# A change to a kernel

A Trainium2 kernel in raw Bass. Each change is traced through the code before it is run; then its result is given, and at the end why.

## The inputs

The reference program's inputs, by name, type and shape:

~~~text
x: float32 [1024, 512]
src: int32 [17408]
dst: int32 [17408]
L0_gnn_W: float32 [512, 512]
L0_gnn_b: float32 [512]
L0_gnn_diffusion_weights: float32 [4]
L0_ffn_Wg: float32 [512, 64]
L0_ffn_bg: float32 [64]
L0_ffn_W1: float32 [64, 512, 256]
L0_ffn_b1: float32 [64, 256]
L0_ffn_W2: float32 [64, 256, 512]
L0_ffn_b2: float32 [64, 512]
L0_ffn_gamma: float32 [512]
L0_ffn_beta: float32 [512]
L1_gnn_W1: float32 [512, 1024]
L1_gnn_att_src1: float32 [8, 128]
L1_gnn_att_dst1: float32 [8, 128]
L1_gnn_b1: float32 [1024]
L1_gnn_W2: float32 [1024, 512]
L1_gnn_att_src2: float32 [8, 64]
L1_gnn_att_dst2: float32 [8, 64]
L1_gnn_b2: float32 [512]
L1_ffn_Wr: float32 [512, 8]
L1_ffn_br: float32 [8]
L1_ffn_W1: float32 [8, 512, 256]
L1_ffn_b1: float32 [8, 256]
L1_ffn_W2: float32 [8, 256, 512]
L1_ffn_b2: float32 [8, 512]
~~~

## The kernel

This version passes the check below. Parts that the changes do not touch are left out, as marked.

~~~python
from contextlib import ExitStack
import concourse.bass as bass
from concourse import mybir
ALU = mybir.AluOpType
ACT = mybir.ActivationFunctionType
F32 = mybir.dt.float32
F32R = mybir.dt.float32r
BF16 = mybir.dt.bfloat16
F16 = mybir.dt.float16
I32 = mybir.dt.int32
U32 = mybir.dt.uint32
X = mybir.AxisListType.X
RMAX = bass.bass_isa.ReduceOp.max
P = 128
KIB = 1024
NEG = -1.0e30
LN_EPS = 1e-5
NEG_SLOPE = 0.2
def build(nc, ins, out):
    x_d, src_d, dst_d = ins["x"], ins["src"], ins["dst"]
    N, D = x_d.shape
    E = src_d.shape[0]
    NT = N // P
    KD = D // P
# ... lines 25 to 29 left out
    HEADS, CH1 = ins["L1_gnn_att_src1"].shape
    CH2 = ins["L1_gnn_att_src2"].shape[1]
    F1 = HEADS * CH1
    KF = F1 // P
    EC = 4
    EP = EC * P
    EQ = E // EP
    assert E % EP == 0 and EQ <= P and N == 8 * P
    ctx = ExitStack()
    with ctx:
        used = []
        def sem(name):
            used.append(nc.alloc_semaphore(name))
            return used[-1]
# ... lines 44 to 49 left out
        def place(name, shape, dt, at):
            return nc.alloc_sbuf_tensor_at(name, shape, dt, offset=BASE + at)
# ... lines 52 to 54 left out
        PS = ctx.enter_context(nc.psum_tensor("PS", [P, 8, 512], F32))
# ... lines 56 to 58 left out
        CT = place("CT", [P, NT, N], F32, 48 * KIB)
        mask = place("mask", [P, NT, N], BF16, 80 * KIB)
        iota = place("iota", [P, N], F16, 96 * KIB)
        ident = place("ident", [P, P], F32, 98 * KIB)
        onesb = place("onesb", [P, P], BF16, 98 * KIB + 512)
        before = place("before", [P, P], BF16, 98 * KIB + 768)
        zerob = place("zerob", [P, 512], BF16, 99 * KIB)
# ... lines 66 to 83 left out
        def bcast(v, n):
            return v.rearrange("(o n) -> o n", o=1).to_broadcast([P, n])
# ... lines 86 to 99 left out
                    def link(ins):
                        n[0] += 1
                        ins.then_inc(s_chain, 1)
                        dve.wait_ge(s_chain, n[0])
# ... lines 104 to 122 left out
                def _(act):
                    act.wait_ge(s_stat, 1)
                    act.activation(sq[:], ve[:], ACT.Sqrt).then_inc(s_sqrt, 1)
                    for t in range(NT):
                        act.wait_ge(s_turned, t + 1)
                        act.copy(xT[:, :, t * P:(t + 1) * P],
                                 PS[:, t % 2, :].rearrange("p (k n) -> p k n", k=KD)).then_inc(s_moved, 1)
# ... lines 130 to 157 left out
        rows = place("rows", [1, 6, NT], F32, 206 * KIB + 256)
# ... lines 159 to 167 left out
        with nc.Block() as block:
            @block.sync
            def _(sp):
                sp.dma_start(dstq[:], dst_d.rearrange("(q e) -> q e", e=EP)).then_inc(s_in_e, 16)
                sp.dma_start(srcq[:], src_d.rearrange("(q e) -> q e", e=EP)).then_inc(s_in_e, 16)
                sp.dma_start(x[:], x_d.rearrange("(t p) d -> p t d", p=P)).then_inc(s_in_x, 16)
                sp.dma_start(W0[:], ins["L0_gnn_W"].rearrange("(k p) n -> p k n", p=P)).then_inc(s_in_w, 16)
                sp.dma_start(b0[:], bcast(ins["L0_gnn_b"], D)).then_inc(s_in_w, 16)
                sp.dma_start(wdiff[:], bcast(ins["L0_gnn_diffusion_weights"], STEPS + 1)).then_inc(s_in_w, 16)
# ... lines 177 to 179 left out
                def link(ins):
                    n[0] += 1
                    ins.then_inc(s_chp, 1)
                    pool.wait_ge(s_chp, n[0])
# ... lines 184 to 204 left out
            def _(dve):
                n = [0]
                def link(ins):
                    n[0] += 1
                    ins.then_inc(s_chain, 1)
                    dve.wait_ge(s_chain, n[0])
# ... lines 211 to 240 left out
                for t in range(NT):
                    first = dve.value_load(rowi[0:1, 0, t:t + 1], min_val=0, max_val=NT * EQ)
# ... lines 243 to 285 left out
            def _(pe):
# ... lines 287 to 296 left out
                for t in range(NT):
                    first = pe.value_load(rowi[0:1, 0, t:t + 1], min_val=0, max_val=NT * EQ)
# ... lines 299 to 331 left out
        s_sum, s_cur, s_hi, s_lo, s_acc = (sem("gnn_" + k) for k in ("sum", "cur", "hi", "lo", "acc"))
        s_chain = sem("gnn_chain")
        s_one, s_ln, s_none, s_log = (sem("gnn_" + k) for k in ("one", "ln", "none", "log"))
# ... lines 335 to 387 left out
                def link(ins):
                    n_link[0] += 1
                    ins.then_inc(s_chain, 1)
                    dve.wait_ge(s_chain, n_link[0])
# ... lines 392 to 421 left out
        def routing(name, X0, K, logits_w, bias_d, b2_d, flat, NB, xs, xln, xT, sb, prefetch):
            s_w, s_log, s_logm, s_exp, s_pick = (sem(f"{name}_{k}") for k in ("w", "logits", "moved", "exp", "pick"))
# ... lines 424 to 430 left out
            first, more, off, offo, nbi = sb["first"], sb["more"], sb["off"], sb["offo"], sb["nbi"]
# ... lines 432 to 437 left out
            with nc.Block() as block:
# ... lines 439 to 489 left out
                def _(dve):
                    n = [0]
                    def link(ins):
                        n[0] += 1
                        ins.then_inc(s_chain, 1)
                        dve.wait_ge(s_chain, n[0])
# ... lines 496 to 518 left out
                    last = dve.tensor_tensor(M[:].rearrange("p t k e -> p (t k) e"),
# ... lines 520 to 555 left out
                    if K > 1:
# ... lines 557 to 562 left out
                        for t in range(NT):
                            last = dve.scalar_tensor_tensor(sw[:, t, :], M[:, t, 1, :], top[:, t, 1:2], sw[:, t, :],
# ... lines 565 to 571 left out
                    rows = cnt if flat else more
# ... lines 573 to 596 left out
        def router_buffers(tag, X0, K, NB, flat, at, scratch=None):
# ... lines 598 to 610 left out
            for group in (names, passing):
                if group is passing:
                    made["end"] = at
                    at = at if scratch is None else scratch
# ... lines 615 to 650 left out
        def wait(eng, s, v):
            if not isinstance(v, int) or v > 0:
                eng.wait_ge(s, v)
# ... lines 654 to 666 left out
        def attention_vectors(pool):
# ... lines 668 to 672 left out
            def fetch(i):
                W_d, _, _, _, k, c = parts[i]
# ... lines 675 to 704 left out
        def experts(tag, blocks, table, W1_d, W2_d, b1_d, xs, ys, rows, loop, s_w, fetched, owner=None,
# ... lines 706 to 721 left out
            s_t, s_tm, s_h, s_hm, s_y, s_ym = (sem(tag + "_" + k) for k in ("t", "tm", "h", "hm", "y", "ym"))
            s_hh, s_hl, s_wh, s_wl = (sem(f"{tag}_{k}") for k in ("hh", "hl", "wh", "wl"))
            s_b1, s_b1t, s_b1m = (sem(tag + "_" + k) for k in ("b1", "b1t", "b1m"))
# ... lines 725 to 728 left out
            with nc.Block() as block:
                @block.gpsimd
                def _(pool):
                    pool.memset(xg[HALF:P, :, :], 0.0).then_inc(s_clear, 1)
                    pool.wait_ge(s_clear, 1)
                    if beside is not None:
                        beside(pool)
                @block.sync
                def _(sp):
                    sp.dma_start(b1s[0:NX, :], b1_d).then_inc(s_b1, 16)
                    def body(e, g, j, last):
                        wait(sp, s_y, e - 3)
                        row = first_row(sp, table, e, rows)
                        load_rows(sp, e, row, j)
                        if not fetched or not isinstance(e, int) or e >= 4:
                            load_weights(sp, W1_d, W2_d, expert(sp, e), j, s_w)
                    sp.wait_ge(s_clear, 1)
                    loop(sp, body)
                @block.tensor
                def _(pe):
# ... lines 749 to 778 left out
                    def body(e, g, j, last):
                        if not last:
                            turn(e + 1, g + 1 if j == 3 else g, (j + 1) % 4)
                        hidden(e, g, j)
                        if not (isinstance(e, int) and e == 0):
                            output(e - 1, (j + 3) % 4)
# ... lines 785 to 787 left out
                def _(act):
# ... lines 789 to 791 left out
                    def body(e, g, j, last):
# ... lines 793 to 795 left out
                        for c in range(HC):
                            a = act.activation(hT[:, j % 2, c, :], PS[:, 2 + j % 2, c * P:(c + 1) * P], ACT.Relu,
                                               bias=b1T[:, c, col])
# ... lines 799 to 805 left out
                    def upper(e, g, j):
                        act.wait_ge(s_w[j], (g + 1) * 32)
                        wait(act, s_y, e - 1)
                        act.copy(w2h[:, j % 2, :, :], w2r[:, j, :, :]).then_inc(s_wh, 1)
                    def store(e, j):
# ... lines 811 to 813 left out
                        wait(act, s_ys, 16 * (e + 1))
                        act.dma_start(ys[bass.ds(row, P), :], yo[:, j, :]).then_inc(s_ys, 16)
# ... lines 816 to 821 left out
                def _(dve):
                    def turned(e, j):
                        dve.wait_ge(s_t, e + 1)
                        wait(dve, s_h, e - 1)
                        dve.tensor_copy(xgT[:, j % 2, :, :].rearrange("p k n -> p (k n)"), PS[:, j % 2, :]
                                        ).then_inc(s_tm, 1)
                    def moved(e, g, j):
                        dve.wait_ge(s_y, e + 1)
                        wait(dve, s_ys, 16 * (e - 2))
                        dve.tensor_copy(yo[:, j, :], PS[:, 4 + j % 2, :]).then_inc(s_ym, 1)
# ... lines 832 to 837 left out
                    def body(e, g, j, last):
# ... lines 839 to 855 left out
        s_next, s_w, s_xg, s_ys = (sem("x1_" + k) for k in ("next", "w", "xg", "ys"))
        s_t, s_tm, s_h, s_hm, s_y, s_ym = (sem("x1_" + k) for k in ("t", "tm", "h", "hm", "y", "ym"))
        with nc.Block() as block:
            def each(eng, body):
                more = eng.value_load(owni[0:1, NO0:NO0 + 1], min_val=0, max_val=NO0)
                with eng.If(more > 0):
                    with eng.Fori(0, more) as j:
                        eng.wait_ge(s_next, j + 1)
                        body(j)
            @block.sync
            def _(sp):
                def body(j):
                    e = sp.value_load(owni[0:1, bass.ds(j, 1)], min_val=0, max_val=NX0 - 1)
                    row = first_row(sp, starti, j, N * TOPK)
                    sp.dma_start(xg[:, 0, :], xs_dram[0][bass.ds(row, P), :]).then_inc(s_xg, 16)
# ... lines 871 to 875 left out
                    sp.dma_start(ys_dram[0][bass.ds(row, P), :], yo[:, 0, :]).then_inc(s_ys, 16)
# ... lines 877 to 881 left out
            def _(pe):
                def body(j):
# ... lines 884 to 889 left out
                    for c in range(HC):
                        for k in range(KD):
                            mm = pe.matmul(PS[:, 2, c * P:(c + 1) * P], w1r[:, 0, k, c * P:(c + 1) * P],
                                           xgT[:, 0, k, :], start=(k == 0), stop=(k == KD - 1))
                    mm.then_inc(s_h, 1)
                    pe.wait_ge(s_hm, j + 1)
# ... lines 896 to 899 left out
                each(pe, body)
            @block.scalar
            def _(act):
                def body(j):
                    e = act.value_load(owni[0:1, bass.ds(j, 1)], min_val=0, max_val=NX0 - 1)
                    act.wait_ge(s_h, j + 1)
                    for c in range(HC):
                        a = act.activation(hT[:, 0, c, :], PS[:, 2, c * P:(c + 1) * P], ACT.Relu,
                                           bias=b1T[:, c, bass.ds(e, 1)])
                    a.then_inc(s_hm, 1)
                each(act, body)
            @block.vector
            def _(dve):
                def body(j):
                    dve.wait_ge(s_t, j + 1)
                    dve.tensor_copy(xgT[:, 0, :, :].rearrange("p k n -> p (k n)"), PS[:, 0, :]).then_inc(s_tm, 1)
                    dve.wait_ge(s_y, j + 1)
                    dve.tensor_copy(yo[:, 0, :], PS[:, 4, :]).then_inc(s_ym, 1)
                each(dve, body)
# ... lines 919 to 924 left out
        s_yb, s_gb = [sem(f"c0_yb{j}") for j in range(4)], sem("c0_gb")
        s_bias, s_sum, s_stat, s_sqrt, s_chain = (sem("c0_" + k) for k in ("bias", "sum", "stat", "sqrt", "chain"))
        s_scale, s_norm, s_beta, s_scaled = (sem("c0_" + k) for k in ("scale", "norm", "beta", "scaled"))
        with nc.Block() as block:
            @block.sync
            def _(sp):
                sp.dma_start(gamma[:], bcast(ins["L0_ffn_gamma"], D)).then_inc(s_gb, 16)
                sp.dma_start(beta[:], bcast(ins["L0_ffn_beta"], D)).then_inc(s_gb, 16)
            @block.gpsimd
            def _(pool):
                for t in range(NT):
                    if t >= 4:
                        pool.wait_ge(s_sum, t - 3)
                    for k in range(TOPK):
                        pool.indirect_dma_start(yb[:, t % 4, k, :], None, ys_dram[0][0:N * TOPK, :], bass.IndirectOffsetOnAxis(
# ... lines 940 to 944 left out
            def _(pe):
                for t in range(NT):
                    if t >= 4:
                        pe.wait_ge(s_sum, t - 3)
                    pe.matmul(PS[:, t % 4, :], r0["swT"][:, t * P:(t + 1) * P], r0["b2s"][:], start=True,
                              stop=True).then_inc(s_bias, 1)
            @block.scalar
            def _(act):
                act.wait_ge(s_stat, 1)
                act.activation(sq[:], ve[:], ACT.Sqrt).then_inc(s_sqrt, 1)
                act.wait_ge(s_scale, 1)
                for t in range(NT):
                    act.activation(o0[:, t, :], o0[:, t, :], ACT.Identity, bias=shift[:, t:t + 1],
                                   scale=rs[:, t:t + 1]).then_inc(s_norm, 1)
            @block.vector
            def _(dve):
                n = [0]
                def link(ins):
                    n[0] += 1
                    ins.then_inc(s_chain, 1)
                    dve.wait_ge(s_chain, n[0])
                top = r0["top"]
                for t in range(NT):
# ... lines 968 to 970 left out
                    link(dve.scalar_tensor_tensor(o0[:, t, :], yb[:, t % 4, 0, :], top[:, t, 0:1], o0[:, t, :],
                                                  ALU.mult, ALU.add))
                    dve.scalar_tensor_tensor(o0[:, t, :], yb[:, t % 4, 1, :], top[:, t, 1:2], o0[:, t, :],
                                             ALU.mult, ALU.add).then_inc(s_sum, 1)
                    dve.wait_ge(s_sum, t + 1)
# ... lines 976 to 980 left out
                link(dve.reciprocal(tq[:], sq[:]))
                link(dve.tensor_tensor(tq[:], tq[:], ve[:], ALU.mult))
                link(dve.tensor_tensor(tq[:], tq[:], sq[:], ALU.add))
                link(dve.tensor_scalar(tq[:], tq[:], 0.5, None, ALU.mult))
                link(dve.reciprocal(rs[:], tq[:]))
                dve.scalar_tensor_tensor(shift[:], mv[:, :, 0], -1.0, rs[:], ALU.mult, ALU.mult).then_inc(s_scale, 1)
                dve.wait_ge(s_gb, 32)
                dve.wait_ge(s_beta, NT)
                for t in range(NT + 1):
                    if t < NT:
                        dve.wait_ge(s_norm, t + 1)
                        dve.tensor_tensor(o0[:, t, :], o0[:, t, :], gamma[:], ALU.mult).then_inc(s_scaled, 1)
                    if t:
# ... lines 994 to 1000 stand in the diff
        b1T2 = place("b1T2", [P, HEADS], F32, 97 * KIB + 512)
        dn = place("dn", [P, 12], F32, 97 * KIB + 544)
        rd = place("rd", [P, 12], F32, 97 * KIB + 608)
        spare = place("spare", [P, HEADS], F32, 97 * KIB + 672)
# ... lines 1005 to 1055 stand in the diff
                    for half in range(2):
                        sp.dma_start(W[:, :, half * FH:(half + 1) * FH], W_d.rearrange(
                            "(k p) n -> p k n", p=P)[:, :, half * FH:(half + 1) * FH]).then_inc(s_w[half], 16)
                    if not final:
                        with nc.allow_non_contiguous_dma(reason="one value per head and partition"):
                            sp.dma_start(b1T2[:], bias_d.rearrange("(h c) -> c h", c=CH)).then_inc(s_bias, 16)
# ... lines 1062 to 1239 stand in the diff
                        n = 2 * HEADS
                        for t in range(NT):
                            n += 2
                            link(dve.tensor_tensor(zo[:, t, :], zo[:, t, :], bias[:], ALU.add), n - 1)
                            link(dve.tensor_reduce(dn[:, 0:1], zo[:, t, :], X, ALU.max), n)
                            dve.tensor_scalar(nmt[:, t:t + 1], dn[:, 0:1], -1.0, None, ALU.mult).then_inc(s_z, 1)
                            dve.wait_ge(s_z, t + 1)
                        dve.wait_ge(s_ln, 1)
                        link(dve.tensor_tensor(ve[:], ve[:], nmt[:], ALU.subtract), n + 1)
                        for t in range(NT):
                            last = dve.scalar_tensor_tensor(x[:, t, :], zo[:, t, :], ve[:, t:t + 1], x[:, t, :],
                                                            ALU.subtract, ALU.add)
                        link(last, n + 2)
                @block.tensor
                def _(pe):
                    for half in range(2):
                        for k in range(KI):
                            mm = pe.matmul(PS[0:2 * HEADS, 4 + half, :], v[:, k, :], xT[:, k, half * 512:(half + 1) * 512],
                                           start=(k == 0), stop=(k == KI - 1))
# ... lines 1259 to 1331 stand in the diff
        W1t = place("W1t", [P, KD, F1], F32, 16 * KIB)
        phase()
        attend("a1", KD, CH1, xT, W1t, ins["L1_gnn_W1"], v1, h1, ins["L1_gnn_b1"], a_dram[0], q_dram[0], False)
        h2 = place("h2", [P, NT, HEADS, CH2 + 1], F32, 112 * KIB)
        W2t = place("W2t", [P, KF, HEADS * CH2], F32, 129 * KIB)
        phase()
        attend("a2", KF, CH2, x2T, W2t, ins["L1_gnn_W2"], v2, h2, ins["L1_gnn_b2"], a_dram[1], q_dram[1], True)
        xln3 = place("xln3", [P, NT, D], F32, 48 * KIB)
        xT3 = place("xT3", [P, KD, N], F32, 64 * KIB)
        r1 = router_buffers("r1", NX1, 1, NB1, True, 176 * KIB)
        assert r1["end"] <= ARENA
        phase()
        layernorm("ln3", x, xln3, xT3)
        phase()
        routing("rt1", NX1, 1, ins["L1_ffn_Wr"], ins["L1_ffn_br"], ins["L1_ffn_b2"], True, NB1,
                xs_dram[1], xln3, xT3, r1, lambda sp: None)
        def straight(eng, body):
            for n in range(NB1):
                body(n, n // 4, n % 4, n == NB1 - 1)
        phase()
        experts("x2", NB1, r1["starti"], ins["L1_ffn_W1"], ins["L1_ffn_W2"], ins["L1_ffn_b1"], xs_dram[1],
                ys_dram[1], N, straight, s_w1, False, r1["owni"])
        zb = place("zb", [P, NT, D], F32, 130 * KIB)
        phase()
        s_zb, s_bias, s_sum, s_add, s_out = [sem(f"f_zb{t}") for t in range(NT)], sem("f_bias"), sem("f_sum"), sem("f_add"), sem("f_out")
        with nc.Block() as block:
            @block.sync
            def _(sp):
                for t in range(NT):
                    sp.wait_ge(s_add, t + 1)
                    sp.dma_start(out[t * P:(t + 1) * P, :], x[:, t, :]).then_inc(s_out, 16)
                sp.wait_ge(s_out, 16 * NT)
            @block.gpsimd
            def _(pool):
                for t in range(NT):
                    pool.indirect_dma_start(zb[:, t, :], None, ys_dram[1][0:N, :],
                                            bass.IndirectOffsetOnAxis(r1["posi"][:, t, 0:1], 0)).then_inc(s_zb[t], 16)
            @block.tensor
            def _(pe):
                for t in range(NT):
                    pe.matmul(PS[:, t, :], r1["swT"][:, t * P:(t + 1) * P], r1["b2s"][:], start=True, stop=True
                              ).then_inc(s_bias, 1)
            @block.vector
            def _(dve):
                for t in range(NT):
                    dve.wait_ge(s_zb[t], 16)
                    dve.wait_ge(s_bias, t + 1)
                    dve.tensor_tensor(zb[:, t, :], zb[:, t, :], PS[:, t, :], ALU.add).then_inc(s_sum, 1)
                    dve.wait_ge(s_sum, t + 1)
                    dve.scalar_tensor_tensor(x[:, t, :], zb[:, t, :], r1["gate"][:, t:t + 1], x[:, t, :],
                                             ALU.mult, ALU.add).then_inc(s_add, 1)
_NAMES = ["x", "src", "dst", "L0_gnn_W", "L0_gnn_b", "L0_gnn_diffusion_weights", "L0_ffn_Wg", "L0_ffn_bg",
# ... lines 1384 to 1400 left out
~~~

## The check

Each version is built for the chip and then run in the instruction-level simulator with its race detector on. The run must end, and the outputs must be finite and agree with the reference within bounds. A version can fail by a data race, a semaphore race, a deadlock, NaN or inf, wrong values, a read of memory that it has not written, or a refusal by the build. The simulator fills memory that was never written with NaN and refuses most reads of bytes that still belong to an earlier tile.

## Change 1, to the kernel above

~~~diff
--- before.py
+++ after.py
@@ -994,7 +994,6 @@
                         dve.wait_ge(s_scaled, t)
                         last = dve.tensor_tensor(x[:, t - 1, :], x[:, t - 1, :], o0[:, t - 1, :], ALU.add)
                 link(last)
-        RING = 8
         x2T = place("x2T", [P, KF, N], F32, 16 * KIB)
         ab = place("ab", [P, NT, 2 * HEADS], F32, 96 * KIB + 768)
         as02 = place("as02", [P, NT, HEADS], F32, 97 * KIB + 256)
@@ -1005,51 +1004,42 @@
         mrow = place("mrow", [P, 2, NT], F32, 97 * KIB + 704)
         zx = place("zx", [P, NT], F32, 97 * KIB + 768)
         q4 = place("q4", [P, 2, NT], F32, 97 * KIB + 800)
-        asb = place("asb", [P, N], F32, 102 * KIB)
+        RING = 6
+        PR = 4
+        aTs = place("aTs", [2 * HEADS, N], F32, 102 * KIB)
         masked = place("masked", [P, N], F32, 106 * KIB)
         am = place("am", [P, RING, N], F32, 145 * KIB)
-        aTs = place("aTs", [2 * HEADS, N], F32, 173 * KIB)
-        PT = place("PT", [P, 2, N], F32, 177 * KIB)
+        PT = place("PT", [P, PR, N], F32, 169 * KIB)
         adb = place("adb", [P, 2, N], F32, 185 * KIB)
         qb = place("qb", [P, 2, N], F32, 193 * KIB)
         o1 = place("o1", [P, 9, CH1], F32, 201 * KIB)
+        def wide(first_bank):
+            return PS[:, first_bank:first_bank + 2, :].rearrange("p a n -> p (a n)")
         def attend(tag, KI, CH, xT, W, W_d, v, h, bias_d, adr, qdr, final):
             F = HEADS * CH
             FH = F // 2
             PER = min(512 // (CH + 1), 4)
             NBK = -(-NT // PER)
             SLOPE = 1 / NEG_SLOPE
-            MAXED = {1: (0, 1), 2: (2, 3), 3: (4,), 4: (5,), 5: (6,), 6: (7,)}
-            H_UNITS = tuple(range(NT)) if final else (0, 2, 3, 5, 7, 8, 10, 12)
+            PAIRS = HEADS * NT
+            RELU, ASB = wide(4), wide(6)
+            H_AFTER = {(0, 1): 0, (0, 3): 1, (0, 5): 2, (1, 1): 3, (1, 5): 4, (2, 1): 5, (2, 5): 6, (3, 1): 7}
+            H_MOVED = {(0, 4): 0, (0, 6): 1, (1, 0): 2, (1, 4): 3, (2, 0): 4, (2, 4): 5, (3, 0): 6, (3, 4): 7}
+            MAXED = {2: (0,), 3: (1,), 4: (2,), 5: (3,), 6: (4,), 7: (5, 6)}
+            def h_before(hd, s):
+                return sum(at < (hd, s) for at in H_AFTER)
             if final:
                 bias = place(tag + "_bias", [P, F], F32, 133 * KIB)
                 zo = place(tag + "_zo", [P, NT, F], F32, 16 * KIB)
                 zt = place(tag + "_zt", [P, 2, F], F32, 135 * KIB)
-                hs = place(tag + "_hs", [P, 2, NT, CH + 1], F32, 201 * KIB)
-                oT = place(tag + "_oT", [CH + 1, N], F32, 129 * KIB)
+                oT = place(tag + "_oT", [CH + 1, N], F32, 201 * KIB)
             s_in, s_w = [sem(f"{tag}_rows{j}") for j in range(2)], [sem(f"{tag}_w{j}") for j in range(2)]
             s_a, s_am, s_row, s_b, s_bm, s_h, s_hm, s_ones, s_as, s_max, s_q, s_qc, s_qrow = (
                 sem(f"{tag}_{k}") for k in ("a", "am", "row", "b", "bm", "h", "hm", "ones", "as", "max", "q", "qc",
                                             "qrow"))
             s_bias, s_relu, s_sum, s_all, s_exp, s_O, s_ev, s_tr, s_xm, s_chain = (
                 sem(f"{tag}_{k}") for k in ("bias", "relu", "sum", "scores", "exp", "O", "ev", "tr", "xm", "chain"))
-            s_hs, s_oT, s_z, s_ze, s_ln = (sem(f"{tag}_{k}") for k in ("hs", "oT", "z", "ze", "ln"))
-            early = [asb[:], am[:, 6, :]]
-            def pairs(eng, body):
-                body(0, False)
-                with eng.Fori(1, HEADS // 2 - 1) as g:
-                    body(g, False)
-                body(HEADS // 2 - 1, True)
-            def one(h):
-                return slice(h, h + 1) if isinstance(h, int) else bass.ds(h, 1)
-            def of(tensor, s, h):
-                return tensor[:, s, h:h + 1] if isinstance(h, int) else tensor[:, s, bass.ds(h, 1)]
-            def ahead(g, k, d, last):
-                if k + d < 2 * NT:
-                    return g, k + d
-                return None if last else (g + 1, k + d - 2 * NT)
-            def first(g, k):
-                return isinstance(g, int) and g == 0 and k < NT
+            s_oT, s_z, s_ze, s_ln = (sem(f"{tag}_{k}") for k in ("oT", "z", "ze", "ln"))
             with nc.Block() as block:
                 @block.sync
                 def _(sp):
@@ -1062,178 +1052,153 @@
                     sp.wait_ge(s_am, 1)
                     sp.dma_start(adr, aTs[:]).then_inc(s_row, 16)
                     sp.wait_ge(s_row, 16)
-                    sp.dma_start(early[0], bcast(adr[0], N)).then_inc(s_as, 16)
-                    sp.wait_ge(s_as, 16)
-                    sp.dma_start(early[1], bcast(adr[1], N)).then_inc(s_as, 16)
-                    sp.wait_ge(s_as, 32)
                     for hd in range(HEADS):
+                        if hd >= 2:
+                            sp.wait_ge(s_exp, NT * (hd - 1))
+                        sp.dma_start(adb[:, hd % 2, :], bcast(adr[HEADS + hd], N)).then_inc(s_in[hd % 2], 16)
                         sp.wait_ge(s_q, hd + 1)
                         with nc.allow_non_contiguous_dma(reason="one value per tile and partition"):
                             sp.dma_start(qdr[hd].rearrange("(t p) -> p t", p=P), q4[:, hd % 2, :]).then_inc(s_qrow, 16)
-                        if hd >= 1 and hd + 1 < HEADS:
-                            sp.dma_start(asb[:], bcast(adr[hd + 1], N)).then_inc(s_as, 16)
                         sp.wait_ge(s_qrow, 16 * (hd + 1))
-                        if hd >= 2:
-                            sp.wait_ge(s_exp, NT * (hd - 1))
-                        sp.dma_start(adb[:, hd % 2, :], bcast(adr[HEADS + hd], N)).then_inc(s_in[hd % 2], 16)
                         sp.dma_start(qb[:, hd % 2, :], bcast(qdr[hd], N)).then_inc(s_in[hd % 2], 16)
-                        if final and hd == 2:
+                        if final and hd == 4:
                             sp.wait_ge(s_hm, 2 * NT)
                             sp.dma_start(bias[:], bcast(bias_d, F)).then_inc(s_bias, 16)
-                def rows_in(eng, g, k):
-                    eng.wait_ge(s_in[k // NT], (g + 1) * 32)
+                def rows_in(eng, hd):
+                    eng.wait_ge(s_in[hd % 2], (hd // 2 + 1) * 32)
+                @block.gpsimd
+                def _(pool):
+                    pool.memset(h[:, :, :, CH:CH + 1], 1.0).then_inc(s_ones, 1)
+                    for k in range(PAIRS):
+                        hd, s = k // NT, k % NT
+                        if s == 0:
+                            rows_in(pool, hd)
+                        wait(pool, s_exp, k - RING + 1)
+                        pool.tensor_tensor(am[:, k % RING, :], CT[:, s, :], qb[:, hd % 2, :], ALU.add
+                                           ).then_inc(s_sum, 1)
                 @block.scalar
                 def _(act):
-                    def relu(g, k):
-                        if k % NT == 0:
-                            rows_in(act, g, k)
-                        wait(act, s_exp, 16 * g + k - RING + 1)
-                        act.activation(am[:, k % RING, :], adb[:, k // NT, :], ACT.Relu, bias=of(ab, k % NT, 2 * g + k // NT)
+                    def relu(k):
+                        hd, s = k // NT, k % NT
+                        if s == 0:
+                            rows_in(act, hd)
+                        wait(act, s_all, k)
+                        act.activation(RELU, adb[:, hd % 2, :], ACT.Relu, bias=ab[:, s, HEADS + 0 - HEADS + hd:hd + 1]
                                        ).then_inc(s_relu, 1)
-                    def exp(g, k):
-                        act.wait_ge(s_all, 16 * g + k + 1)
-                        wait(act, s_O, 16 * g + k - 1)
-                        act.activation(PT[:, k % 2, :], am[:, k % RING, :], ACT.Exp, bias=of(as02, k % NT, 2 * g + k // NT),
+                    def exp(k):
+                        hd, s = k // NT, k % NT
+                        act.wait_ge(s_all, k + 1)
+                        wait(act, s_O, k - PR + 1)
+                        act.activation(PT[:, k % PR, :], am[:, k % RING, :], ACT.Exp, bias=as02[:, s, hd:hd + 1],
                                        scale=1 - NEG_SLOPE).then_inc(s_exp, 1)
-                    def moved(hd, parity):
+                    def moved(hd):
                         act.wait_ge(s_O, NT * hd + NT)
                         wait(act, s_tr, hd)
-                        act.copy(oT[:], PS[0:CH + 1, 2 * parity:2 * parity + 2, :].rearrange("p a n -> p (a n)")
-                                 ).then_inc(s_oT, 1)
-                    def out(hd):
-                        act.wait_ge(s_tr, hd + 1)
-                        act.activation(x2T[:, one(hd), :].rearrange("p o n -> p (o n)"),
-                                       PS[:, 6:8, :].rearrange("p a n -> p (a n)"), ACT.Relu,
-                                       bias=b1T2[:, one(hd)]).then_inc(s_xm, 1)
+                        act.copy(oT[:], PS[0:CH + 1, 0:2, :].rearrange("p a n -> p (a n)")).then_inc(s_oT, 1)
+                    def out(hd, half):
+                        act.wait_ge(s_tr, 2 * hd + half + 1)
+                        act.activation(x2T[:, hd, half * 512:(half + 1) * 512], PS[:, 3, :], ACT.Relu,
+                                       bias=b1T2[:, hd:hd + 1]).then_inc(s_xm, 1)
                     def h_moved(half, t, bank):
                         act.wait_ge(s_h, half * NT + t + 1)
                         act.copy(h[:, t, half * HEADS // 2:(half + 1) * HEADS // 2, 0:CH],
                                  PS[:, bank, 0:FH].rearrange("p (h c) -> p h c", c=CH)).then_inc(s_hm, 1)
-                    def body(g, last):
-                        for k in range(2 * NT):
-                            if u := ahead(g, k, 6, last):
-                                relu(*u)
-                            exp(g, k)
-                            if isinstance(g, int) and g == 0 and k in H_UNITS:
-                                h_moved(1, H_UNITS.index(k), 7)
-                            if final and k % NT == 2 and not first(g, k):
-                                moved(2 * g + k // NT - 1, (k // NT + 1) % 2)
-                            if not final and k % NT == 1 and not (isinstance(g, int) and g == 0):
-                                out(2 * g + k // NT - 2)
                     act.wait_ge(s_a, 1)
                     act.copy(aTs[:], PS[0:2 * HEADS, 4:6, :].rearrange("p a n -> p (a n)")).then_inc(s_am, 1)
                     for t in range(NT):
                         h_moved(0, t, t % 2)
                     if not final:
                         act.wait_ge(s_bias, 16)
-                    act.wait_ge(s_row, 16)
-                    act.wait_ge(s_b, 1)
-                    act.wait_ge(s_max, 2 * NT)
-                    for k in range(6):
-                        relu(0, k)
-                    pairs(act, body)
+                    act.wait_ge(s_bm, 2)
+                    relu(0)
+                    for k in range(PAIRS):
+                        hd, s = k // NT, k % NT
+                        if k + 1 < PAIRS:
+                            relu(k + 1)
+                        exp(k)
+                        if (hd, s) in H_MOVED:
+                            h_moved(1, H_MOVED[hd, s], 3)
+                        if final and s == 1 and hd:
+                            moved(hd - 1)
+                        if not final and s == 6 and hd:
+                            out(hd - 1, 0)
+                        if not final and s == 1 and hd >= 2:
+                            out(hd - 2, 1)
                     if not final:
-                        out(HEADS - 2)
-                        out(HEADS - 1)
+                        out(HEADS - 2, 1)
+                        out(HEADS - 1, 0)
+                        out(HEADS - 1, 1)
                     else:
-                        moved(HEADS - 1, 1)
+                        moved(HEADS - 1)
                         for t in range(NT):
                             act.wait_ge(s_z, t + 1)
                             act.activation(zt[:, t % 2, :], zo[:, t, :], ACT.Exp, bias=nmt[:, t:t + 1],
                                            accum_out=sq[:, t:t + 1]).then_inc(s_ze, 1)
                             act.wait_ge(s_ze, t + 1)
                         act.activation(ve[:], sq[:], ACT.Ln).then_inc(s_ln, 1)
-                @block.gpsimd
-                def _(pool):
-                    pool.memset(h[:, :, :, CH:CH + 1], 1.0).then_inc(s_ones, 1)
-                    def staged(hd, parity):
-                        wait(pool, s_O, NT * (hd - 1))
-                        pool.tensor_copy(hs[:, parity, :, :], h[:, :, one(hd), :].rearrange("p t o c -> p (t o) c")
-                                         ).then_inc(s_hs, 1)
-                    if final:
-                        pool.wait_ge(s_ones, 1)
-                        pool.wait_ge(s_hm, NT)
-                        staged(0, 0)
-                    def body(g, last):
-                        for k in range(2 * NT):
-                            if k % NT == 0:
-                                rows_in(pool, g, k)
-                            if final and k % NT == 5 and not (last and k > NT):
-                                if isinstance(g, int) and g == 0 and k > NT:
-                                    pool.wait_ge(s_hm, 2 * NT)
-                                staged(2 * g + k // NT + 1, (k // NT + 1) % 2)
-                            pool.wait_ge(s_relu, 16 * g + k + 1)
-                            pool.tensor_tensor(am[:, k % RING, :], am[:, k % RING, :], qb[:, k // NT, :], ALU.add
-                                               ).then_inc(s_sum, 1)
-                    pairs(pool, body)
                 @block.vector
                 def _(dve):
                     def link(ins, n, s=s_chain):
                         ins.then_inc(s, 1)
                         dve.wait_ge(s, n)
-                    def maxed(hd, t, parity, rows):
+                    def maxed(hd, t):
                         if t == 0:
-                            dve.wait_ge(s_as, 16 * (hd + 1))
+                            dve.wait_ge(s_as, hd + 1)
                         wait(dve, s_max, NT * hd + t)
                         dve.memset(spare[:, t:t + 1], 0.0)
-                        dve.tensor_tensor_reduce(masked[:], rows, mask[:, t, :], 1.0, -3.0e38, ALU.add, ALU.max,
-                                                 mrow[:, parity, t:t + 1]).then_inc(s_max, 1)
-                    def q(hd, parity):
+                        dve.tensor_tensor_reduce(masked[:], ASB, mask[:, t, :], 1.0, -3.0e38, ALU.add, ALU.max,
+                                                 mrow[:, hd % 2, t:t + 1]).then_inc(s_max, 1)
+                    def q(hd):
                         dve.wait_ge(s_max, NT * hd + NT)
-                        a_dst = ab[:, :, HEADS + hd:HEADS + hd + 1] if isinstance(hd, int) else \
-                            ab[:, :, bass.ds(HEADS + hd, 1)]
-                        a_dst = a_dst.rearrange("p t o -> p (t o)")
-                        link(dve.tensor_tensor(zx[:], mrow[:, parity, :], a_dst, ALU.add), 3 * hd + 1, s_qc)
+                        a_dst = ab[:, :, HEADS + hd:HEADS + hd + 1].rearrange("p t o -> p (t o)")
+                        link(dve.tensor_tensor(zx[:], mrow[:, hd % 2, :], a_dst, ALU.add), 3 * hd + 1, s_qc)
                         link(dve.scalar_tensor_tensor(zx[:], zx[:], SLOPE, zx[:], ALU.mult, ALU.max), 3 * hd + 2, s_qc)
                         link(dve.tensor_tensor(zx[:], a_dst, zx[:], ALU.subtract), 3 * hd + 3, s_qc)
                         wait(dve, s_qrow, 16 * (hd - 1))
-                        dve.tensor_scalar(q4[:, parity, :], zx[:], 1 / (SLOPE - 1), None, ALU.mult).then_inc(s_q, 1)
-                    def counted(g, k):
-                        dve.wait_ge(s_sum, 16 * g + k + 1)
-                        dve.tensor_tensor(am[:, k % RING, :], am[:, k % RING, :], CT[:, k % NT, :], ALU.add
-                                          ).then_inc(s_all, 1)
-                    def normed(hd, parity):
+                        dve.tensor_scalar(q4[:, hd % 2, :], zx[:], 1 / (SLOPE - 1), None, ALU.mult).then_inc(s_q, 1)
+                    def counted(k):
+                        dve.wait_ge(s_sum, k + 1)
+                        dve.wait_ge(s_relu, k + 1)
+                        dve.tensor_tensor(am[:, k % RING, :], RELU, am[:, k % RING, :], ALU.add).then_inc(s_all, 1)
+                    def normed(hd):
                         if final:
                             dve.wait_ge(s_tr, hd + 1)
-                            parity = 2
                         else:
                             dve.wait_ge(s_O, NT * hd + NT)
-                        O = PS[:, parity * NBK:(parity + 1) * NBK, 0:PER * (CH + 1)].rearrange(
-                            "p b (t c) -> p b t c", c=CH + 1)
+                        bank = 2 if final else 0
+                        O = PS[:, bank:bank + NBK, 0:PER * (CH + 1)].rearrange("p b (t c) -> p b t c", c=CH + 1)
                         link(dve.tensor_scalar(dn[:, 0:NBK * PER].rearrange("p (b t) -> p b t", t=PER), O[:, :, :, CH],
                                                1e-16, None, ALU.add), 2 * hd + 1)
                         link(dve.reciprocal(rd[:, 0:NBK * PER], dn[:, 0:NBK * PER]), 2 * hd + 2)
                         scale = rd[:, 0:NBK * PER].rearrange("p (b t) -> p b t", t=PER).unsqueeze(3).to_broadcast(
                             [P, NBK, PER, CH])
                         if final:
-                            dst = zo[:, :, hd * CH:(hd + 1) * CH] if isinstance(hd, int) else \
-                                zo[:, :, bass.ds(hd * CH, CH)]
+                            dst = zo[:, :, hd * CH:(hd + 1) * CH]
                         else:
-                            wait(dve, s_tr, hd)
+                            wait(dve, s_tr, 2 * hd)
                             dst = o1[:, 0:NBK * PER, :]
                         dve.tensor_tensor(dst.rearrange("p (b t) c -> p b t c", t=PER), O[:, :, :, 0:CH], scale,
                                           ALU.mult).then_inc(s_ev, 1)
-                    def body(g, last):
-                        for k in range(2 * NT):
-                            parity = k // NT
-                            if not last:
-                                for t in MAXED.get(k % NT, ()):
-                                    maxed(2 * g + parity + 2, t, parity, asb[:])
-                                if k % NT == 6:
-                                    q(2 * g + parity + 2, parity)
-                            counted(g, k)
-                            if k % NT == (7 if final else 7) and not first(g, k):
-                                normed(2 * g + parity - 1, (parity + 1) % 2)
                     dve.wait_ge(s_b, 1)
-                    dve.tensor_copy(ab[:].rearrange("p t h -> p (t h)"), PS[:, 6, 0:NT * 2 * HEADS]).then_inc(s_bm, 1)
+                    dve.tensor_copy(ab[:].rearrange("p t h -> p (t h)"), PS[:, 3, 0:NT * 2 * HEADS]).then_inc(s_bm, 1)
                     dve.wait_ge(s_bm, 1)
-                    dve.tensor_scalar(as02[:], ab[:, :, 0:HEADS], NEG_SLOPE, None, ALU.mult)
+                    dve.tensor_scalar(as02[:], ab[:, :, 0:HEADS], NEG_SLOPE, None, ALU.mult).then_inc(s_bm, 1)
                     for hd in range(2):
                         for t in range(NT):
-                            maxed(hd, t, hd, early[hd])
-                        q(hd, hd)
-                    pairs(dve, body)
-                    normed(HEADS - 1, 1)
+                            maxed(hd, t)
+                        q(hd)
+                    for k in range(PAIRS):
+                        hd, s = k // NT, k % NT
+                        counted(k)
+                        if s == 0 and hd and hd + 1 < HEADS:
+                            maxed(hd + 1, NT - 1)
+                            q(hd + 1)
+                        if hd and s == (4 if final else 1):
+                            normed(hd - 1)
+                        if hd + 2 < HEADS:
+                            for t in MAXED.get(s, ()):
+                                maxed(hd + 2, t)
+                    normed(HEADS - 1)
                     if final:
                         dve.wait_ge(s_ev, HEADS)
                         dve.wait_ge(s_bias, 16)
@@ -1259,73 +1224,91 @@
                     mm.then_inc(s_a, 1)
                     pe.wait_ge(s_am, 1)
                     for t in range(NT):
-                        mm = pe.transpose(PS[:, 6, t * 2 * HEADS:(t + 1) * 2 * HEADS], aTs[:, t * P:(t + 1) * P],
+                        mm = pe.transpose(PS[:, 3, t * 2 * HEADS:(t + 1) * 2 * HEADS], aTs[:, t * P:(t + 1) * P],
                                           ident[0:2 * HEADS, 0:2 * HEADS])
                     mm.then_inc(s_b, 1)
+                    def a_row(hd):
+                        wait(pe, s_max, NT * hd)
+                        for half in range(2):
+                            mm = pe.matmul(PS[:, 6 + half, :], ident[0:2 * HEADS, hd:hd + 1].to_broadcast([2 * HEADS, P]),
+                                           aTs[:, half * 512:(half + 1) * 512], start=True, stop=True)
+                        mm.then_inc(s_as, 1)
                     def h_tile(half, t, bank):
                         for k in range(KI):
                             mm = pe.matmul(PS[:, bank, 0:FH], xT[:, k, t * P:(t + 1) * P],
                                            W[:, k, half * FH:(half + 1) * FH], start=(k == 0), stop=(k == KI - 1))
                         mm.then_inc(s_h, 1)
+                    def gather(hd, s):
+                        if s == 0:
+                            wait(pe, s_ev, hd)
+                            for b in range(NBK):
+                                pe.matmul(PS[:, b, 0:PER * (CH + 1)], onesb[:], zerob[:, 0:PER * (CH + 1)],
+                                          start=True, stop=False)
+                        pe.wait_ge(s_exp, NT * hd + s + 1)
+                        for d in range(NT):
+                            mm = pe.matmul(PS[:, d // PER, (d % PER) * (CH + 1):(d % PER + 1) * (CH + 1)],
+                                           PT[:, (NT * hd + s) % PR, d * P:(d + 1) * P], h[:, s, hd, :], start=False,
+                                           stop=(s == NT - 1 and d in (NT - 1, *range(PER - 1, NT, PER))))
+                        mm.then_inc(s_O, 1)
+                    def columns(hd, s):
+                        if s == 0:
+                            wait(pe, s_oT, hd)
+                        pe.wait_ge(s_exp, NT * hd + s + 1)
+                        for half in range(2):
+                            mm = pe.matmul(PS[0:CH + 1, half, :], h[:, s, hd, :],
+                                           PT[:, (NT * hd + s) % PR, half * 512:(half + 1) * 512], start=(s == 0),
+                                           stop=(s == NT - 1))
+                        mm.then_inc(s_O, 1)
+                    def rows(hd, moved):
+                        pe.wait_ge(s_oT, hd + 1)
+                        wait(pe, s_ev, hd)
+                        wait(pe, s_hm, NT + moved)
+                        for d in range(NT):
+                            mm = pe.transpose(PS[:, 2 + d // PER, (d % PER) * (CH + 1):(d % PER + 1) * (CH + 1)],
+                                              oT[:, d * P:(d + 1) * P], ident[0:CH + 1, 0:CH + 1])
+                        mm.then_inc(s_tr, 1)
+                    def turned(hd, half, moved):
+                        pe.wait_ge(s_ev, hd + 1)
+                        wait(pe, s_xm, 2 * hd + half)
+                        pe.wait_ge(s_hm, NT + moved)
+                        for d in range(NT // 2):
+                            mm = pe.transpose(PS[:, 3, d * P:(d + 1) * P], o1[:, half * NT // 2 + d, :], ident[:])
+                        mm.then_inc(s_tr, 1)
+                    a_row(0)
                     pe.wait_ge(s_w[0], 16)
                     for t in range(NT):
                         wait(pe, s_hm, t - 1)
                         h_tile(0, t, t % 2)
+                        if t == 4:
+                            a_row(1)
                     pe.wait_ge(s_w[1], 16)
                     pe.wait_ge(s_hm, NT)
                     pe.wait_ge(s_ones, 1)
-                    def gather(g, k):
-                        s, parity = k % NT, k // NT
-                        if s == 0:
-                            wait(pe, s_ev, 2 * g + parity - 1)
-                            for b in range(NBK):
-                                pe.matmul(PS[:, parity * NBK + b, 0:PER * (CH + 1)], onesb[:], zerob[:, 0:PER * (CH + 1)],
-                                          start=True, stop=False)
-                        pe.wait_ge(s_exp, 16 * g + k + 1)
-                        moving = h[:, s, one(2 * g + parity), :].rearrange("p o c -> p (o c)")
-                        for d in range(NT):
-                            mm = pe.matmul(PS[:, parity * NBK + d // PER, (d % PER) * (CH + 1):(d % PER + 1) * (CH + 1)],
-                                           PT[:, k % 2, d * P:(d + 1) * P], moving, start=False,
-                                           stop=(s == NT - 1 and d in (NT - 1, *range(PER - 1, NT, PER))))
-                        mm.then_inc(s_O, 1)
-                    def columns(g, k):
-                        s, parity = k % NT, k // NT
-                        if s == 0:
-                            pe.wait_ge(s_hs, 2 * g + parity + 1)
-                            wait(pe, s_oT, 2 * g + parity - 1)
-                        pe.wait_ge(s_exp, 16 * g + k + 1)
-                        for half in range(2):
-                            mm = pe.matmul(PS[0:CH + 1, 2 * parity + half, :], hs[:, parity, s, :],
-                                           PT[:, k % 2, half * 512:(half + 1) * 512], start=(s == 0),
-                                           stop=(s == NT - 1))
-                        mm.then_inc(s_O, 1)
-                    def rows(hd):
-                        pe.wait_ge(s_oT, hd + 1)
-                        wait(pe, s_ev, hd)
-                        for d in range(NT):
-                            mm = pe.transpose(PS[:, 2 * NBK + d // PER, (d % PER) * (CH + 1):(d % PER + 1) * (CH + 1)],
-                                              oT[:, d * P:(d + 1) * P], ident[0:CH + 1, 0:CH + 1])
-                        mm.then_inc(s_tr, 1)
-                    def turned(hd):
-                        pe.wait_ge(s_ev, hd + 1)
-                        wait(pe, s_xm, hd)
-                        for d in range(NT):
-                            mm = pe.transpose(PS[:, 6 + d // 4, (d % 4) * P:(d % 4 + 1) * P], o1[:, d, :], ident[:])
-                        mm.then_inc(s_tr, 1)
-                    def body(g, last):
-                        for k in range(2 * NT):
-                            if isinstance(g, int) and g == 0 and k in H_UNITS:
-                                wait(pe, s_hm, NT + H_UNITS.index(k))
-                                h_tile(1, H_UNITS.index(k), 7)
-                            columns(g, k) if final else gather(g, k)
-                            if final and k % NT == 4 and not first(g, k):
-                                rows(2 * g + k // NT - 1)
-                            if not final and k % NT == 7 and not first(g, k):
-                                if isinstance(g, int) and g == 0:
-                                    pe.wait_ge(s_hm, 2 * NT)
-                                turned(2 * g + k // NT - 1)
-                    pairs(pe, body)
-                    rows(HEADS - 1) if final else turned(HEADS - 1)
+                    pe.wait_ge(s_bm, 1)
+                    turns = 0
+                    for k in range(PAIRS):
+                        hd, s = k // NT, k % NT
+                        if s == 0 and hd + 2 < HEADS:
+                            a_row(hd + 2)
+                        columns(hd, s) if final else gather(hd, s)
+                        if (hd, s) in H_AFTER:
+                            t = H_AFTER[hd, s]
+                            wait(pe, s_hm, NT + t)
+                            if final:
+                                wait(pe, s_ev, hd if s > 2 else hd - 1)
+                            else:
+                                wait(pe, s_xm, turns)
+                            h_tile(1, t, 3)
+                        if final and s == 2 and hd:
+                            rows(hd - 1, h_before(hd, s))
+                        if not final and s in (3, 7) and hd:
+                            turned(hd - 1, s // 7, h_before(hd, s))
+                            turns += 1
+                    if final:
+                        rows(HEADS - 1, NT)
+                    else:
+                        turned(HEADS - 1, 0, NT)
+                        turned(HEADS - 1, 1, NT)
         phase()
         layernorm("ln2", x, xln, xT)
         h1 = place("h1", [P, NT, HEADS, CH1 + 1], F32, 112 * KIB)
~~~

### Trace

1. The diff, hunk by hunk.
   - RING goes from 8 to 6 and PR = 4 is new. `asb` and `early` go. `aTs` moves to 102 KiB and PT becomes four slots at 169 KiB.
   - `wide` gives RELU = banks 4-5 and ASB = banks 6-7.
   - H_AFTER and H_MOVED replace H_UNITS and spread the second-half h tiles over heads 0 to 3. `hs` goes and `oT` moves to 201 KiB.
   - sp: the `asb` row DMAs go, and the adb load comes before the q wait.
   - pool: CT + qb goes into am. act: relu goes to PSUM, and `out` is split in halves on bank 3.
   - dve: `counted` adds RELU to am, and `maxed` reads ASB.
   - pe: `a_row` is new, bank 3 serves transposes and h tiles, and `turned` is split in halves.

2. Sizes. `assert N == 8 * P` gives N = 1024 and NT = 8. PS[:, t%2, :] viewed as KD × 128 gives KD = 4, D = 512. x2T[:, hd, :] indexed by head, with bias laid out c by h on P partitions, gives CH1 = 128. h1 is 8·HEADS·129·4 bytes from 112 KiB, and am starts at 145 KiB; HEADS = 8 gives 33024 bytes, ending at 144.25 KiB. So F1 = 1024, FH = 512, KF = 8. zo is added to x, so HEADS·CH2 = 512 and CH2 = 64. In a1 PER = 3 and NBK = 3; in a2 PER = 4 and NBK = 2.

3. SBUF map. aTs 102-106, masked 106-110, am six slots 145-169, PT 169-185, adb 185-193, qb 193-201, o1 201-205.5 or oT 201-205 KiB. `rows` is at 206.25. No overlap among these.

4. Does the ring hold? Pool writes am slot k%6 after `wait(pool, s_exp, k - RING + 1)`; for k = 6 that is s_exp ≥ 1, so exp(0) has read slot 0. For PT, exp(4) waits s_O ≥ 1, after gather 0. RELU: relu(k+1) waits s_all ≥ k+1, so counted(k) has read it. All three are closed by those waits.

5. ASB. a_row(2) at PE k = 0 waits s_max ≥ 16, met before dve's loop. a_row(3) at k = 8 waits s_max ≥ 24: tiles 0-6 of head 2 come at dve s = 2..7 of head 0, and tile 7 after counted(8), which needs only relu(8) and sum(8). Does relu(8) need PE k = 8? It needs rows of head 1 (q(1), before the loop) and s_all ≥ 8. No cycle.

6. Operands: `tensor_tensor_reduce` has ASB in PSUM and mask in SBUF; `counted` has RELU in PSUM and am in SBUF. The Trainium skill allows one PSUM tensor input for a VectorE instruction, so both are legal. Pool touches only SBUF. The broadcast stationary `ident[0:16, hd:hd+1]` is a one-hot selection of a row; the Trainium skill does not say that a zero step there is refused.

7. Bank 3 in a1, order by hand. h_tile(1,3) at PE k = 9; h_moved 3 at act k = 12. turned(0,0) at k = 11 waits s_hm ≥ 8 + 4 = 12. Act reaches k = 12 because exp(12) needs s_O ≥ 9, already met. out(0,0) comes at act k = 14. h_tile(1,4) at k = 13 waits s_xm ≥ 1, met by it. exp(14) needs s_O ≥ 11, met. h_moved 4 is at act k = 16. turned(0,1) at k = 15 waits s_hm ≥ 13, met at act k = 16, where exp(16) needs s_O ≥ 13. normed(1) at dve k = 17 waits s_tr ≥ 2, and gather(2,0) waits s_ev ≥ 2. No cycle, and bank 3 users are ordered.

8. End of a1. normed(7) waits s_tr ≥ 14, given by turned(6,1) at (7,7); turned(7,0) waits s_xm ≥ 14, given by out(6,1) after the loop. It terminates.

9. The spread of h tiles keeps W and xT live longer. Is anything else placed on their bytes? `W1t = place("W1t", [P, KD, F1], F32, 16 * KIB)` covers 16-32 KiB; `x2T = place("x2T", [P, KF, N], F32, 16 * KIB)` covers 16-48 KiB. x2T is written by `out` in a1, and W1t is read by h_tile in the same block. Formerly every turned in group 0 came after `pe.wait_ge(s_hm, 2 * NT)`; that wait is replaced with `NT + moved`.

10. Follow it. out(0,0) writes x2T[:, 0, 0:512], bytes 0-2047 of W1t: W[:, 0, 0:512], the first half, already used. Harmless. out(0,1) at act k = 17 writes x2T[:, 0, 512:1024], bytes 2048-4095: W[:, 0, 512:1024], the second half's weights for k = 0. Who still needs them? H_AFTER has (2,1): 5, (2,5): 6, (3,1): 7. h_tile(1,5) runs at PE k = 17 after `wait(pe, s_xm, turns)` with turns = 2, that is after out(0,1) is complete. It then reads relu outputs in place of weights.

11. Is it a race? Tile 4's matmuls are complete before, since act waited s_h ≥ 13 in h_moved 4 at k = 16. Tile 5 is after through s_xm ≥ 2. The write is ordered on both sides, so the overwrite happens on every schedule and no unordered pair is there. out(1,0) writes a first-half range; out(1,1) at (3,1) writes W[:, 1, 512:1024], and h_tile(1,7) waits s_xm ≥ 4, so tile 7 loses two k blocks. h1 of heads 4-7 for source tiles 5-7 is therefore wrong.

12. a2 has the same shape. zo is at 16 KiB, 16-32 KiB, over xT = x2T. normed(0) at dve k = 12 waits s_tr ≥ 1; rows(0) waits only s_hm ≥ 12. h_tile(1,4) at (1,5) waits s_ev ≥ 1, so it reads x2T after zo[:, :, 0:64] has replaced parts of its blocks 0-3. Again ordered, again wrong. The bias at 133 KiB over W2t waits s_hm ≥ 16, which closes that one.

13. a2 progress: rows(1) at k = 18 waits s_hm ≥ 14, act k = 20, where exp(20) needs s_O ≥ 17, met. rows(2) at k = 26 waits s_hm ≥ 16, act k = 28, exp(28) needs s_O ≥ 25, met. No hang.

14. Are the wrong numbers finite? The overwritten weights are relu outputs, finite. The score maxima come from a, computed from v and xT before the overwrite, so exponents in a1 stay bounded. a2's rest on its own maxima. NaN is not expected. The bytes are written memory inside bounds, so an unwritten read is not expected either.

15. Weighing: the synchronisation and banks hold, but the live range of W1t (and of x2T in a2) now crosses writes to the same bytes, on every schedule and in order. Three of eight source tiles for half the heads are spoilt, far beyond rounding. The forecast is a run that ends with finite, wrong outputs; a race report is the lesser possibility.

Verdict before the run: it gives wrong values (chance of passing: 4 in 100).

### Result

The version read memory that it had not written, or went out of bounds.

~~~text
RuntimeError: Attempt to read data for sbuf tensor W1t_6655 (id: 134) accessed memory that's potentially conflicting with
  - x2T_6514 (line 51, 
~~~

## Trying a fix

Steps 9 to 12 found this fault. `W1t_6655` (id 134) is the weight tile read by `h_tile`, and `x2T_6514`, from line 51 in `place`, its overwriter; the message is cut there. All second-half tiles must finish before the first `out` in a1 and `normed` in a2.

~~~diff
--- before.py
+++ after.py
@@ -1024,6 +1024,6 @@
             PAIRS = HEADS * NT
             RELU, ASB = wide(4), wide(6)
-            H_AFTER = {(0, 1): 0, (0, 3): 1, (0, 5): 2, (1, 1): 3, (1, 5): 4, (2, 1): 5, (2, 5): 6, (3, 1): 7}
-            H_MOVED = {(0, 4): 0, (0, 6): 1, (1, 0): 2, (1, 4): 3, (2, 0): 4, (2, 4): 5, (3, 0): 6, (3, 4): 7}
+            H_AFTER = {(0, t): t for t in range(NT)}
+            H_MOVED = {((t + 3) // NT, (t + 3) % NT): t for t in range(NT)}
             MAXED = {2: (0,), 3: (1,), 4: (2,), 5: (3,), 6: (4,), 7: (5, 6)}
             def h_before(hd, s):
~~~

`turned(0, 0)` and `rows(0)` now wait for `s_hm` 16, so `x2T` and `zo` are written after every weight read. The new risk is a cycle: tile 6 is moved at `exp(9)` and tile 7 at `exp(10)`, before `maxed(3, 0)` blocks on `a_row(3)`, and both PE tiles precede `columns(1, 0)`. No bytes are added. A later fault hidden by this one, such as one in a2, remains the main doubt. Chance of passing: 84 in 100.

The patched version passed the check.

The run confirms that finishing the second-half tiles early ends the refusal; it was not run on a chip. The patch cures a1 and a2, though no run tested a2's part alone. "before the first `out` in a1" is too strict: `out(0, 0)` touches first-half weights already used, so the limit is `out(0, 1)`. The limit named for a2 is too strict as well: `normed(0)` writes 64 columns of each `zo` tile, and of tiles 4 to 7 only tile 4 reads bytes under them. Tiles 5, 6 and 7 have to be read before `normed(2)`, `normed(4)` and `normed(6)`. Given up is the spread of these tiles over heads 0 to 3; all eight now fall in head 0.

## Why change 1 failed

The rule is the check's: most reads of bytes that now belong to another tile are refused, whatever values they hold. Before the change, a1 had `pe.wait_ge(s_hm, 2 * NT)` ahead of the first `turned`. In a2, PE order served: `H_UNITS` put all tiles at k = 0 to 7, and the first `rows`, which `normed` awaits, came at k = 12. By the code a chip would multiply relu outputs as weights (not run).

The trace in hindsight. Steps 9 to 11 reached the right bytes and the right order. Step 14 went wrong: "The bytes are written memory inside bounds, so an unwritten read is not expected either." It took any written byte as readable. The check section says that the simulator refuses most reads of bytes that belong to another tile, so ownership is tested as well as written state. The run is refused at such a read, before any output can be compared, so wrong values cannot be the first failure. Step 15 repeated the mistake by weighing only values against a race.

Step 12's second fault, `zo` over x2T while h_tile(1, 4) still has to read it, was not reached by the failing run. In the patched version `rows(0)` waits for `s_hm` ≥ 16, so normed(0) writes `zo` after all h tiles.

To carry over. When a change delays reads of a buffer whose address is reused, check each late read against the new owner's first write to those bytes; the read must be ordered before that write. If the write is ordered first, this simulator refuses most such reads instead of letting wrong values through; if neither is ordered first, the two race.
